# A change to a kernel

A Trainium2 kernel in raw Bass. Each change is traced through the code before it is run; then its result is given, and at the end why.

## The inputs

The reference program's inputs, by name, type and shape:

~~~text
L0_attn_a_x: float32 [4, 1024, 128]
L0_attn_a_Wq: float32 [128, 128]
L0_attn_a_bq: float32 [128]
L0_attn_a_Wk: float32 [128, 128]
L0_attn_a_bk: float32 [128]
L0_attn_a_Wv: float32 [128, 128]
L0_attn_a_bv: float32 [128]
L0_attn_a_Wo: float32 [128, 128]
L0_attn_a_bo: float32 [128]
L0_attn_a_layerscale: float32 [128]
L0_attn_b_Wq: float32 [128, 1024]
L0_attn_b_Wk: float32 [128, 1024]
L0_attn_b_Wv: float32 [128, 1024]
L0_attn_b_Wo: float32 [1024, 128]
L0_ffn_ln_g: float32 [128]
L0_ffn_ln_b: float32 [128]
L0_ffn_router_w: float32 [128, 8]
L0_ffn_eg: float32 [8, 128]
L0_ffn_eb: float32 [8, 128]
L0_ffn_W1: float32 [8, 128, 512]
L0_ffn_b1: float32 [8, 512]
L0_ffn_W2: float32 [8, 128, 512]
L0_ffn_b2: float32 [8, 512]
L0_ffn_Wo: float32 [8, 512, 128]
L0_ffn_bo: float32 [8, 128]
~~~

## The kernel

This version passes the check below. Parts that the changes do not touch are left out, as marked.

~~~python
import math
from contextlib import ExitStack
import concourse.bass as bass
from concourse import mybir
F32 = mybir.dt.float32
F32R = mybir.dt.float32r
ALU = mybir.AluOpType
ACT = mybir.ActivationFunctionType
AX = mybir.AxisListType.X
P = 128
D = 128
BATCH = 4
SEQ = 1024
TPB = SEQ // P
TILES = BATCH * TPB
HALF = 512
# ... lines 17 to 23 left out
class Chain:
# ... lines 25 to 33 left out
    def mark(self, ins):
        ins.then_inc(self.sem, 1)
        self.k += 1
        return self.base + self.k
    def wait(self, value):
        self.eng.wait_ge(self.sem, value)
# ... lines 40 to 45 left out
class Norm:
    def __init__(self, sb, shared, rows, calls, ways=1):
# ... lines 48 to 51 left out
        self.before = shared.norms
# ... lines 53 to 57 left out
    def centre(self, dve, chain, src, dst, n, call, way=0):
        sums, mean, shape = self.sums[way], self.mean[way], list(src.shape)
        chain.link(dve.tensor_reduce(self.wide(sums, n, shape)[0], src, AX, ALU.add))
        chain.link(dve.tensor_scalar(mean[:, 0:n], sums[:, 0:n], 1.0 / D, None, ALU.mult))
        dve.tensor_tensor(dst, src, self.wide(mean, n, shape)[1], ALU.subtract).then_inc(self.centred, 1)
    def square(self, act, dst, n, call, way=0):
        act.wait_ge(self.centred, self.before + call + 1)
        sq = self.sq[way][:, 0:n * D]
        sq = sq.rearrange("p (n d) -> p n d", d=D) if len(dst.shape) == 3 else sq.rearrange("p (a b d) -> p a b d", b=dst.shape[2], d=D)
        act.activation(sq, dst, ACT.Square).then_inc(self.squared, 1)
    def variance(self, dve, chain, n, call, way=0, gain=1.0, add=EPS):
        dve.wait_ge(self.squared, self.before + call + 1)
        chain.link(dve.tensor_reduce(self.sums[way][:, 0:n], self.sq[way][:, 0:n * D].rearrange("p (n d) -> p n d", d=D), AX, ALU.add))
        dve.tensor_scalar(self.var[way][:, 0:n], self.sums[way][:, 0:n], gain / D, add, ALU.mult, ALU.add).then_inc(self.var_ready, 1)
# ... lines 72 to 74 left out
    def scale(self, dve, chain, dst, n, call, way=0):
# ... lines 76 to 78 left out
        chain.link(dve.tensor_tensor(mean, rstd, rstd, ALU.mult))
        chain.link(dve.tensor_tensor(sums, mean, var, ALU.mult))
        chain.link(dve.tensor_scalar(mean, sums, -0.5, 1.5, ALU.mult, ALU.add))
        chain.link(dve.tensor_tensor(rstd, rstd, mean, ALU.mult))
        return dve.tensor_tensor(dst, dst, self.wide(self.rstd[way], n, list(dst.shape))[1], ALU.mult)
SQUARE_AT, ROOT_AT, FOLD_AT = 8, 11, 13
def sigmoid_attention(nc, X, ident, w, folded, shared):
    with ExitStack() as ctx:
        sb = lambda name, shape, dt=F32: ctx.enter_context(nc.sbuf_tensor("a_" + name, shape, dt))
        bank = lambda name: ctx.enter_context(nc.psum_tensor("a_" + name, [P, HALF], F32))
        sem = lambda name: ctx.enter_context(nc.semaphore("a_" + name))
# ... lines 90 to 98 left out
        hT = sb("hT", [P, SEQ])
        qkv = [sb(f"qkv{i}", [P, TPB, 3, D]) for i in range(2)]
        qkT = [sb(f"qkT{i}", [P, 2, SEQ]) for i in range(2)]
        AT = sb("AT", [P, 3, HALF])
        oT = sb("oT", [P, SEQ])
# ... lines 104 to 106 left out
        score = [bank(f"score{i}") for i in range(2)]
        acc = [bank(f"acc{i}") for i in range(2)]
        proj = [bank(f"proj{i}") for i in range(2)]
        loaded = sem("loaded")
# ... lines 111 to 119 left out
        scored = sem("scored")
# ... lines 121 to 125 left out
        with nc.allow_non_contiguous_dma("small vectors, once"), nc.Block() as block:
            @block.sync
            def _(sp):
                for i, name in enumerate(("Wq", "Wk", "Wv", "Wo")):
                    sp.dma_start(wnat[:, i, :], w["L0_attn_a_" + name]).then_inc(loaded, 16)
                for i, name in enumerate(("bq", "bk", "bv")):
                    sp.dma_start(bqkv[:, i, :], w["L0_attn_a_" + name].partition_broadcast(P)).then_inc(loaded, 16)
                sp.dma_start(bo[:], w["L0_attn_a_bo"].partition_broadcast(P)).then_inc(loaded, 16)
                sp.dma_start(ls[:], w["L0_attn_a_layerscale"].partition_broadcast(P)).then_inc(loaded, 16)
# ... lines 135 to 140 left out
            def _(pe):
                def turn_tokens(b):
                    pe.wait_ge(hn_ready, b + 1)
                    for g in range(2):
                        for j in range(4):
                            last = pe.transpose(ring[g][:, j * P:(j + 1) * P], hn[:, 4 * g + j, :], ident[:])
                        last.then_inc(turned, 1)
# ... lines 148 to 154 left out
                def turn_qk(b, g):
# ... lines 156 to 159 left out
                    for j in range(4):
                        last = pe.transpose(ring[g % 2][:, j * P:(j + 1) * P], qkv[b % 2][:, 4 * (g % 2) + j, g // 2, :], ident[:])
                    last.then_inc(turned, 1)
                def scores(b, u):
# ... lines 164 to 166 left out
                    pe.matmul(score[u % 2][:], qkT[b % 2][:, 1, t * P:(t + 1) * P], qkT[b % 2][:, 0, h * HALF:(h + 1) * HALF],
                              start=True, stop=True).then_inc(scored, 1)
# ... lines 169 to 177 left out
                pe.wait_ge(loaded, 9 * 16)
                for i in range(4):
                    last = pe.transpose(ring[0][:, i * P:(i + 1) * P], wnat[:, i, :], ident[:])
                last.then_inc(w_turned, 1)
# ... lines 182 to 184 left out
                for b in range(BATCH):
                    pe.wait_ge(evac, 6 * b + 6)
                    scores(b, 0)
                    for u in range(2 * TPB):
                        if u + 1 < 2 * TPB:
                            scores(b, u + 1)
# ... lines 191 to 201 left out
                    for h in range(2):
                        pe.wait_ge(o_ready, 2 * b + h + 1)
                        for j in range(4):
                            last = pe.matmul(proj[h][:, j * D:(j + 1) * D], oT[:, (4 * h + j) * P:(4 * h + j + 1) * P],
                                             wT[:, 3, :], start=True, stop=True)
                        last.then_inc(proj_done, 1)
            @block.scalar
            def _(act):
                def copy_tokens(b):
                    for g in range(2):
                        act.wait_ge(turned, 6 * b + g + 1)
                        act.activation(hT[:, g * HALF:(g + 1) * HALF], ring[g][:], ACT.Copy).then_inc(evac, 1)
                def copy_qk(b, g):
                    act.wait_ge(turned, 6 * b + 3 + g)
                    act.activation(qkT[b % 2][:, g // 2, (g % 2) * HALF:(g % 2 + 1) * HALF], ring[g % 2][:], ACT.Copy).then_inc(evac, 1)
# ... lines 217 to 235 left out
                for b in range(BATCH):
                    clear.act(act, b)
                    for u in range(2 * TPB):
                        act.wait_ge(scored, 16 * b + u + 1)
                        if u >= 3:
                            act.wait_ge(pv_done, 16 * b + u - 2)
                        act.activation(AT[:, u % 3, :], score[u % 2][:], ACT.Sigmoid, bias=neg_log[:],
                                       scale=1.0 / math.sqrt(D)).then_inc(attn_ready, 1)
                        if b + 1 < BATCH:
                            beside(b + 1, u)
                    for h in range(2):
                        act.wait_ge(pv_done, 16 * b + 15 + h)
                        act.activation(oT[:, h * HALF:(h + 1) * HALF], acc[h][:], ACT.Copy).then_inc(o_ready, 1)
                clear.act_end(act)
            @block.vector
            def _(dve):
# ... lines 252 to 260 left out
                def norms(b):
                    qk, more = qkv[b % 2][:, :, 0:2, :], b + 1 < BATCH
                    norm.centre(dve, chain, qk, qk, 2 * TPB, 2 * b + 1, 0)
# ... lines 264 to 268 left out
                    norm.scale(dve, chain, qk, 2 * TPB, 2 * b + 1, 0).then_inc(qk_ready, 1)
                    if more:
                        norm.scale(dve, chain, hn[:], TPB, 2 * b + 2, 1).then_inc(hn_ready, 1)
                def update(b):
                    for h in range(2):
# ... lines 274 to 277 left out
                        chain.link(dve.tensor_tensor(upd[:, h], upd[:, h], wide(ls), ALU.mult))
                        dve.tensor_tensor(Xh, Xh, upd[:, h], ALU.add).then_inc(proj_taken, 1)
                dve.memset(neg_log[:], -math.log(float(SEQ))).then_inc(consts, 1)
                norm.centre(dve, chain, tokens(0), hn[:], TPB, 0, 1)
                norm.variance(dve, chain, TPB, 0, 1)
                norm.scale(dve, chain, hn[:], TPB, 0, 1).then_inc(hn_ready, 1)
                dve.wait_ge(loaded, 9 * 16)
# ... lines 285 to 298 left out
EXPERTS = 8
HIDDEN = 512
HC = HIDDEN // P
ROWS = 512
BLOCKS = (2 * BATCH * SEQ - EXPERTS) // ROWS + EXPERTS
MOST = BATCH * SEQ // ROWS
PLACES = EXPERTS * MOST + 1
CLAMP = 10000.0
class ExpertWeights:
    def __init__(self, nc):
        dram = lambda name, shape: nc.dram_tensor(name, shape, F32, kind="Internal").ap()
# ... lines 310 to 326 left out
class Fold:
    def __init__(self, sb, sem, w, folded):
# ... lines 329 to 334 left out
        self.vec_loaded, self.made, self.scaled, self.bias_ready = (sem("fold_" + n) for n in ("vec_loaded", "made", "scaled", "bias_ready"))
        self.loaded, self.stored = ([sem(f"fold_{n}{i}") for i in range(2)] for n in ("loaded", "stored"))
        self.VECTORS = 16 * (2 + 2 * EXPERTS)
    def sync(self, sp):
        def load(e):
            for a, name in enumerate(("W1", "W2")):
                sp.dma_start(self.wbuf[e % 2][:, a, :], self.w["L0_ffn_" + name][e, :, :]).then_inc(self.loaded[e % 2], 16)
        sp.dma_start(self.eg[:], self.w["L0_ffn_eg"].rearrange("e d -> d e")).then_inc(self.vec_loaded, 16)
        sp.dma_start(self.eb[:], self.w["L0_ffn_eb"].rearrange("e d -> d e")).then_inc(self.vec_loaded, 16)
        for a, name in enumerate(("b1", "b2")):
# ... lines 345 to 358 left out
    def pool(self, pool):
        pool.wait_ge(self.vec_loaded, self.VECTORS)
        for e in range(EXPERTS):
            pool.wait_ge(self.loaded[e % 2], 32 * (e // 2 + 1))
            if e >= 2:
                pool.wait_ge(self.stored[e % 2], 32 * (e // 2))
            pool.tensor_tensor(self.wg[e % 2][:], self.wbuf[e % 2][:],
                               self.eg[:, e:e + 1].unsqueeze(2).to_broadcast([P, 2, HIDDEN]), ALU.mult).then_inc(self.scaled, 1)
    def tensor(self, pe, e, bank):
        if e == 0:
            pe.wait_ge(self.vec_loaded, self.VECTORS)
        pe.wait_ge(self.loaded[e % 2], 32 * (e // 2 + 1))
        for a in range(2):
            for c in range(HC):
                last = pe.matmul(bank[:, a * HC + c:a * HC + c + 1], self.wbuf[e % 2][:, a, c * P:(c + 1) * P],
                                 self.eb[:, e:e + 1], start=True, stop=True)
        last.then_inc(self.made, 1)
    def vector(self, dve, chain, e, bank):
# ... lines 377 to 381 left out
        dve.wait_ge(self.made, e + 1)
        chain.link(dve.tensor_tensor(bout[:, 0:2, :].rearrange("p a c -> p (a c)"), bank[:, 0:2 * HC], self.b12[:, e, :], ALU.add))
        dve.tensor_scalar(bout[:, 2, :], bout[:, 1, :], -1.0, -20.0, ALU.mult, ALU.add)
        dve.tensor_scalar(bout[:, 3, :], bout[:, 1, :], -1.0, 20.0, ALU.mult, ALU.add).then_inc(self.bias_ready, 1)
# ... lines 386 to 391 left out
        sb = lambda name, shape, dt=F32: ctx.enter_context(nc.sbuf_tensor(tag + name, shape, dt))
# ... lines 393 to 395 left out
def sort_tokens(nc, X, ident, w, slots, gates, blocks, sorted_rows, shared, tag):
    E8 = EXPERTS
    HT = 2 * TPB
    with ExitStack() as ctx:
        sb = lambda name, shape, dt=F32: ctx.enter_context(nc.sbuf_tensor(tag + name, shape, dt))
        bank = lambda name: ctx.enter_context(nc.psum_tensor(tag + name, [P, HALF], F32))
        sem = lambda name: ctx.enter_context(nc.semaphore(tag + name))
# ... lines 403 to 408 left out
        xfT = [sb(f"xfT{i}", [P, SEQ]) for i in range(2)]
        tri = sb("tri", [P, E8, E8])
        before = sb("before", [P, P])
# ... lines 412 to 439 left out
        (loaded, normed, gained, xf_ready, turned, evac, routed, consts, picked_ready, counted, gap_ready, exp_ready,
         slots_ready, moved) = (sem(n) for n in ("loaded", "normed", "gained", "xf_ready", "turned", "evac", "routed", "consts",
# ... lines 442 to 444 left out
        with nc.Block() as block:
            @block.sync
            def _(sp):
                sp.dma_start(gain[:], w["L0_ffn_ln_g"].partition_broadcast(P)).then_inc(loaded, 16)
                sp.dma_start(shift[:], w["L0_ffn_ln_b"].partition_broadcast(P)).then_inc(loaded, 16)
                sp.dma_start(rw[:], w["L0_ffn_router_w"]).then_inc(loaded, 16)
            @block.gpsimd
            def _(pool):
# ... lines 453 to 463 left out
                pool.iota(origin[:], pattern=[[BATCH * SEQ, E8]], **imprecise).then_inc(consts, 1)
                pool.wait_ge(loaded, 48)
                wide = lambda t: t[:].unsqueeze(1).to_broadcast([P, TPB, D])
                def gain_and_bias(b):
                    pool.wait_ge(normed, b + 1)
                    pool.tensor_tensor(xn[b % 2][:], xn[b % 2][:], wide(gain), ALU.mult).then_inc(gained, 1)
# ... lines 470 to 489 left out
            def _(pe):
                pe.wait_ge(loaded, 48)
                for b in range(BATCH):
                    way = b % 2
                    pe.wait_ge(xf_ready, b + 1)
                    for g in range(2):
                        for t in range(4):
                            last = pe.transpose(turn[2 * way + g][:, t * P:(t + 1) * P], xn[way][:, 4 * g + t, :], ident[:])
                        last.then_inc(turned, 1)
                    pe.wait_ge(evac, 2 * b + 2)
                    for t in range(TPB):
                        last = pe.matmul(lg[way][:, t * EXPERTS:(t + 1) * EXPERTS], xfT[way][:, t * P:(t + 1) * P], rw[:], start=True, stop=True)
                    last.then_inc(routed, 1)
# ... lines 503 to 511 left out
            def _(act):
                for j in range(BATCH // 2):
# ... lines 514 to 517 left out
                    for way in range(2):
                        b = 2 * j + way
                        for g in range(2):
                            act.wait_ge(turned, 2 * b + g + 1)
                            act.activation(xfT[way][:, g * HALF:(g + 1) * HALF], turn[2 * way + g][:], ACT.Copy).then_inc(evac, 1)
# ... lines 523 to 528 left out
            def _(dve):
                chain = Chain(dve, shared)
                link, tt, ts = chain.link, dve.tensor_tensor, dve.tensor_scalar
                def route(j):
                    tiles = [slice((2 * j + way) * TPB, (2 * j + way + 1) * TPB) for way in range(2)]
# ... lines 534 to 539 left out
                    for way in range(2):
                        norm.scale(dve, chain, xn[way][:], TPB, 4 * j + way, way).then_inc(normed, 1)
# ... lines 542 to 546 left out
                    for way in range(2):
                        link(norm.scale(dve, chain, zall[:, tiles[way], :], TPB, 4 * j + 2 + way, way))
# ... lines 549 to 551 left out
                def find_rows(j):
                    T = slice(j * HT, (j + 1) * HT)
# ... lines 554 to 557 left out
                    link(tt(cmp2[:], cmp2[:], tri[:].unsqueeze(1).to_broadcast(full), ALU.mult))
                    link(tt(cmp[:], cmp[:], cmp2[:], ALU.add))
                    link(dve.tensor_reduce(rank[:], cmp[:], AX, ALU.add))
# ... lines 561 to 566 left out
                    link(dve.tensor_tensor_scan(flat(prefix), flat(first_zero), flat(per_tile), 0.0, ALU.mult, ALU.add))
                    link(tt(place[j + 1][:].unsqueeze(2), place[j][:].unsqueeze(2), prefix[:, :, HT - 1:HT], ALU.add))
                    link(tt(prefix[:], prefix[:], per_tile[:], ALU.subtract))
                    link(tt(prefix[:], prefix[:], place[j][:].unsqueeze(2).to_broadcast([P, E8, HT]), ALU.add))
                    link(tt(pos[:], within[:, 0:HT * E8].rearrange("p (n e) -> p n e", e=E8), prefix[:].rearrange("p e n -> p n e"), ALU.add))
                    for k in range(2):
                        link(tt(work[:, T, :], pos[:], picked[:, k, T], ALU.mult))
                        link(dve.tensor_reduce(slot_f[:, k, :], work[:, T, :], AX, ALU.add))
# ... lines 575 to 583 left out
                link(tt(work[:], logits[:], picked[:, 1], ALU.mult))
                link(dve.tensor_reduce(top[:, 1, :], work[:], AX, ALU.add))
                link(dve.tensor_reduce(top[:, 0, :], logits[:], AX, ALU.max))
                tt(top[:, 2, :], top[:, 1, :], top[:, 0, :], ALU.subtract).then_inc(gap_ready, 1)
# ... lines 588 to 590 left out
                link(tt(gates[:, 1, :], gates[:, 0, :], top[:, 3, :], ALU.mult))
                link(tt(total[:], place[2][:], origin[:], ALU.subtract))
                link(tt(cmp3[:], total[:].unsqueeze(2).to_broadcast([P, E8, MOST]), counts_to[:], ALU.is_gt))
                link(dve.tensor_reduce(blocks_of[:], cmp3[:], AX, ALU.add))
                link(dve.tensor_tensor_scan(block_end[:], all_one[:], blocks_of[:], 0.0, ALU.mult, ALU.add))
# ... lines 596 to 598 left out
                link(dve.tensor_reduce(owner[:], ended[:], AX, ALU.add))
                link(tt(ends[:], ended[:], end, ALU.mult))
                link(dve.tensor_reduce(first[:], ends[:], AX, ALU.max))
                link(tt(first[:], block_no[:], first[:], ALU.subtract))
                link(dve.tensor_copy(blocks[:, 0, :], owner[:]))
                link(ts(owner[:], owner[:], float(MOST), None, ALU.mult))
# ... lines 605 to 607 left out
def run_experts(nc, ident, w, folded, blocks, shared, tag):
    QB = ROWS // P
    TURN_AT = 0
    with ExitStack() as ctx:
        sb = lambda name, shape, dt=F32: ctx.enter_context(nc.sbuf_tensor(tag + name, shape, dt))
        bank = lambda name: ctx.enter_context(nc.psum_tensor(tag + name, [P, HALF], F32))
        sem = lambda name: ctx.enter_context(nc.semaphore(tag + name))
# ... lines 615 to 629 left out
        py = [bank(f"py{i}") for i in range(2)]
# ... lines 631 to 643 left out
        with nc.Block() as block:
            @block.sync
            def _(sp):
# ... lines 647 to 657 left out
                def step(j, t, par):
                    known = isinstance(t, int)
# ... lines 660 to 687 left out
            def _(pe):
                def up(t, par, c):
                    n = HC * t + c
                    if not (isinstance(n, int) and n < 2):
# ... lines 692 to 694 left out
                def down(j, t, par, q):
                    if q == 0:
                        pe.wait_ge(down_loaded[par], 32 * (j + 1))
                        pe.wait_ge(hT_ready, HC * (t + 1))
                        if not (isinstance(t, int) and t < 2):
                            pe.wait_ge(y_ready, t - 1)
                    for c in range(HC):
                        last = pe.matmul(py[par][:, q * D:(q + 1) * D], hT[par][:, c, q * P:(q + 1) * P], wo[par][:, c, :],
                                         start=c == 0, stop=c == HC - 1)
                    if q == QB - 1:
                        last.then_inc(down_done, 1)
                def turn_rows(j, t, par):
                    pe.wait_ge(z_loaded[par], 16 * (j + 1))
                    for q in range(QB):
                        last = pe.transpose(turn[:, q * P:(q + 1) * P], z[par][:, q, :], ident[:])
                    last.then_inc(turned, 1)
                def step(j, t, par):
                    pe.wait_ge(up_loaded[par], 32 * (j + 1))
                    pe.wait_ge(zT_ready, t + 1)
                    for c in range(HC):
                        up(t, par, c)
                        if c == 0 and not (isinstance(t, int) and t < 2):
                            down(j - 1, t - 2, par, QB - 1)
                        if c > 0 and not (isinstance(t, int) and t == 0):
# ... lines 719 to 727 left out
            def _(act):
                def tokens(t, par):
                    act.wait_ge(turned, t + 1)
                    act.activation(zT[par][:], turn[:], ACT.Copy).then_inc(zT_ready, 1)
# ... lines 732 to 740 left out
            def _(dve):
                chain = Chain(dve, shared)
                def finish(j, t, par):
                    dve.wait_ge(down_done, t + 1)
                    if not isinstance(t, int) or t >= 2:
# ... lines 746 to 755 left out
                def step(j, t, par):
                    for c in range(HC):
                        if c < HC - 1:
                            clip_x2(j, t, par, c + 1)
                        elif not (isinstance(t, int) and t == BLOCKS - 1):
                            clip_x2(j + par, t + 1, 1 - par, 0)
                        product(t, par, c)
                        if c == 1 and not (isinstance(t, int) and t < 2):
                            finish(j - 1, t - 2, par)
                def product(t, par, c):
                    dve.wait_ge(act_ready, HC * t + c + 1)
                    dve.wait_ge(up_done, HC * t + c + 1)
                    dve.scalar_tensor_tensor(hid[c % 2][:], p1[c % 2][:], bias[par][:, 0, c:c + 1], act2[c % 2][:],
                                             ALU.add, ALU.mult).then_inc(x1_taken, 1)
                    dve.wait_ge(x1_taken, HC * t + c + 1)
                    if not (isinstance(t, int) and t < 2) and c == 0:
# ... lines 772 to 787 left out
class Combine:
# ... lines 789 to 805 left out
    def vector(self, dve, X, m):
        for i in range(self.DEPTH):
# ... lines 808 to 811 left out
            dve.scalar_tensor_tensor(X[:, n, :], self.rows[i][:], self.choices.gates[:, k, n:n + 1], X[:, n, :],
                                     ALU.mult, ALU.add).then_inc(self.added, 1)
def combine_and_store(nc, X, choices, folded, out):
    with ExitStack() as ctx:
        sb = lambda name, shape, dt=F32: ctx.enter_context(nc.sbuf_tensor("c_" + name, shape, dt))
        sem = lambda name: ctx.enter_context(nc.semaphore("c_" + name))
# ... lines 818 to 834 left out
HEADS = 16
HD = 64
KV_BLOCK = 64
NB = SEQ // KV_BLOCK
PAIRS = BATCH * HEADS // 2
QT = 2
GT = 2 * QT
GPP = TPB // QT
LAG = 3
BIG = 3.0e38
def head_inputs(nc, X, ident, hT_dram, choices, folded, shared, tag):
    with ExitStack() as ctx:
        sb = lambda name, shape, dt=F32: ctx.enter_context(nc.sbuf_tensor(tag + name, shape, dt))
        sem = lambda name: ctx.enter_context(nc.semaphore(tag + name))
# ... lines 849 to 851 left out
        hT = [sb(f"hT{i}", [P, SEQ]) for i in range(2)]
        ring = [ctx.enter_context(nc.psum_tensor(f"{tag}ring{i}", [P, HALF], F32)) for i in range(4)]
        hn_ready, turned, evac, stored0, stored1 = (sem(n) for n in ("hn_ready", "turned", "evac", "stored0", "stored1"))
        stored = (stored0, stored1)
        with nc.Block() as block:
# ... lines 857 to 860 left out
            def _(dve):
                chain = Chain(dve, shared)
                turns = TPB // combine.PER
                for b in range(BATCH + 1):
                    for turn in range(turns):
# ... lines 866 to 870 left out
                            if n >= 2:
                                dve.wait_ge(evac, 2 * (n - 1))
                                dve.wait_ge(stored[way], 16 * (n // 2))
                            norm.centre(dve, chain, X[:, n * TPB:(n + 1) * TPB, :], hn[way][:], TPB, n, way)
                        if n >= 0 and turn == 1:
                            norm.variance(dve, chain, TPB, n, way)
                        if n >= 0 and turn == 2:
                            norm.scale(dve, chain, hn[way][:], TPB, n, way).then_inc(hn_ready, 1)
                chain.close()
            @block.scalar
            def _(act):
                for n in range(BATCH):
                    way = n % 2
                    norm.square(act, hn[way][:], TPB, n, way)
                    norm.root(act, TPB, n, way)
                    for g in range(2):
                        act.wait_ge(turned, 2 * n + g + 1)
                        act.activation(hT[way][:, g * HALF:(g + 1) * HALF], ring[2 * way + g][:], ACT.Copy).then_inc(evac, 1)
            @block.tensor
            def _(pe):
                for n in range(BATCH):
                    way = n % 2
                    pe.wait_ge(hn_ready, n + 1)
                    for g in range(2):
                        for t in range(4):
                            last = pe.transpose(ring[2 * way + g][:, t * P:(t + 1) * P], hn[way][:, 4 * g + t, :], ident[:])
                        last.then_inc(turned, 1)
            @block.sync
            def _(sp):
                for n in range(BATCH):
                    sp.wait_ge(evac, 2 * (n + 1))
                    sp.dma_start(hT_dram[:, n * SEQ:(n + 1) * SEQ], hT[n % 2][:]).then_inc(stored[n % 2], 16)
                for way in range(2):
                    sp.wait_ge(stored[way], 16 * (BATCH // 2))
def block_softmax_attention(nc, X, ident, w, choices, folded, shared):
    hT_dram = nc.dram_tensor("b_hT", [D, BATCH * SEQ], F32, kind="Internal").ap()
    head_inputs(nc, X, ident, hT_dram, choices, folded, shared, "bh_")
    with ExitStack() as ctx:
        sb = lambda name, shape, dt=F32: ctx.enter_context(nc.sbuf_tensor("b_" + name, shape, dt))
        psum = lambda name, cols: ctx.enter_context(nc.psum_tensor("b_" + name, [P, cols], F32))
# ... lines 911 to 922 stand in the diff
        bsum = [sb(f"bsum{i}", [P, GT, NB]) for i in range(2)]
        neg_m = [sb(f"neg_m{i}", [P, GT]) for i in range(2)]
        run_max = sb("run_max", [P, GT, NB])
        run_sum = sb("run_sum", [P, GT, NB])
        drop = sb("drop", [P, GT, NB])
        rise = sb("rise", [P, GT, NB])
        inv_l = sb("inv_l", [P, GT, NB])
        weight = [sb(f"weight{i}", [P, GT, NB]) for i in range(2)]
        first_low = sb("first_low", [P, GT, NB])
        first_zero = sb("first_zero", [P, GT, NB])
        last_one = sb("last_one", [P, GT, NB])
        pT = [[sb(f"pT{k}{h}", [P, HALF]) for h in range(2)] for k in range(GT)]
        oT = [sb(f"oT{i}", [P, QT * P]) for i in range(2)]
        score = [psum(f"score{i}", SEQ) for i in range(2)]
        turn = [psum(f"turn{i}", HALF) for i in range(2)]
        acc = psum("acc", HALF)
# ... lines 939 to 949 stand in the diff
            for r in range(8):
                slot(0, r, True, r >= LAG)
            with eng.Fori(1, PAIRS // 2) as j:
                for r in range(8):
                    slot(j, r, True, True)
            for r in range(LAG + 1):
                slot(PAIRS // 2, r, False, r < LAG)
        groups = 4 * PAIRS
        def projected(j, r, k, scores):
            if k >= 2 and scores:
                rr, n = r, k - 2
            else:
                return None
            i, par = 2 * j + rr // GPP + 1, (rr // GPP + 1) % 2
            return {0: None, 1: ("qk", i, par, n), 2: ("qk", i, par, 2 + n), 3: ("v", i, par, n)}[rr % GPP]
# ... lines 965 to 971 stand in the diff
                    return (b * SEQ, hp * P) if isinstance(i, int) else (sp.snap(b * SEQ), sp.snap(hp * P))
                def load(par, token, column):
# ... lines 974 to 1013 stand in the diff
                def misc_free():
                    if last_use[0]:
                        pe.wait_ge(*last_use[0])
                def qk_proj(i, par, u):
                    kind, h = u // 2, u % 2
                    misc_free()
                    if u == 0:
                        pe.wait_ge(loaded, 64 * (i + 1))
                    pe.matmul(misc[:], wqkv[par][:, kind, :], hb[par][:, h * HALF:(h + 1) * HALF],
                              start=True, stop=True).then_inc(qk_made, 1)
                    last_use[0] = (qk_taken, 4 * i + u + 1)
                def v_proj(i, par, h):
                    misc_free()
                    for t in range(4):
                        last = pe.matmul(misc[:, t * P:(t + 1) * P], hb[par][:, (4 * h + t) * P:(4 * h + t + 1) * P],
                                         wqkv[par][:, 2, :], start=True, stop=True)
                    last.then_inc(v_made, 1)
                    last_use[0] = (v_taken, 2 * i + h + 1)
                def pv(g, r, kp):
                    par = (r // GPP) % 2
                    pe.wait_ge(evac, 8 * g + 2 * kp + 2)
                    if kp == 0:
                        if not (isinstance(g, int) and g == 0):
                            pe.wait_ge(o_ready, g)
                        pe.wait_ge(v_taken, 2 * (g // GPP) + 2)
                    for kk in range(2):
                        for h in range(2):
                            kt = 2 * kp + kk
                            last = pe.matmul(acc[h * HD:(h + 1) * HD, 0:QT * P], V[par][:, kt, h * HD:(h + 1) * HD],
                                             pT[kp][h][:, kk * QT * P:(kk + 1) * QT * P],
                                             start=kt == 0, stop=kt == TPB - 1)
                    last.then_inc(pv_done, 1)
                def slot(j, r, scores, finish):
                    sl, par = 8 * j + r, r // GPP
# ... lines 1048 to 1066 stand in the diff
                            for h in range(2):
                                if before or k > 0:
                                    pe.wait_ge(evac, 8 * g + 2 * k + h - 1)
# ... lines 1070 to 1076 stand in the diff
                            pv(g - 1, (gr - 1) % 8, 2)
                            pv(g - 1, (gr - 1) % 8, 3)
                        if k == 2 and finish:
                            pv(g, gr, 0)
                            pv(g, gr, 1)
                        if k == 1 and before:
                            misc_free()
                            pe.wait_ge(o_ready, g)
                            hp = ((g - 1) // GPP) % (HEADS // 2)
                            for q in range(QT):
                                last = pe.matmul(misc[:, q * D:(q + 1) * D], oT[(gr - 1) % 2][:, q * P:(q + 1) * P],
                                                 wo[:, bass.ds(hp, 1), :].rearrange("p a d -> p (a d)"), start=True, stop=True)
                            last.then_inc(wo_done, 1)
                            last_use[0] = (wo_taken, g)
                        if k >= 2 and scores:
                            i, nxt = 2 * j + par, (par + 1) % 2
                            if r % GPP == 1:
                                qk_proj(i + 1, nxt, k - 2)
                            if r % GPP == 2:
                                qk_proj(i + 1, nxt, k)
                            if r % GPP == 3:
                                v_proj(i + 1, nxt, k - 2)
                for u in range(4):
                    qk_proj(0, 0, u)
                for h in range(2):
                    v_proj(0, 0, h)
                pe.wait_ge(wo_loaded, 16)
                for r in range(8):
                    slot(0, r, True, r >= LAG)
                with pe.Fori(1, PAIRS // 2) as j:
                    last_use[0] = (v_taken, 4 * j + 2)
                    for r in range(8):
                        slot(j, r, True, True)
                last_use[0] = (v_taken, 2 * PAIRS + 2)
                for r in range(LAG + 1):
# ... lines 1112 to 1124 stand in the diff
                        act.wait_ge(pv_done, 16 * (i - 1))
                    act.activation(V[par][:, 4 * h:4 * h + 4, :].rearrange("p t e -> p (t e)"), misc[:], ACT.Copy).then_inc(v_taken, 1)
                def slot(j, r, scores, finish):
                    sl = 8 * j + r
                    g, gr = sl - LAG, (r - LAG) % 8
                    before = not (isinstance(sl, int) and sl <= LAG)
                    for k in range(GT):
                        if k == 1 and before:
                            act.wait_ge(pv_done, 4 * g)
                            act.activation(oT[(gr - 1) % 2][:], acc[:, 0:QT * P], ACT.Copy).then_inc(o_ready, 1)
                        if finish:
                            for h in range(2):
                                act.wait_ge(turned, 8 * g + 2 * k + h + 1)
                                if before:
                                    act.wait_ge(pv_done, 4 * g + k - 3)
# ... lines 1140 to 1146 stand in the diff
                            act.wait_ge(max_ready, 4 * sl + k + 1)
                            if k == 0 and not (isinstance(sl, int) and sl < 4):
                                act.wait_ge(turned, 8 * (sl - 3))
                            act.activation(prob[r % 4][k][:], score[k % 2][:], ACT.Exp,
                                           bias=neg_m[r % 2][:, k:k + 1]).then_inc(prob_ready, 1)
                        if k == 0 and not (isinstance(sl, int) and sl == 0) and (scores or r == 0):
# ... lines 1153 to 1171 stand in the diff
                                      ALU.add).then_inc(sum_ready, 1)
                def slot(j, r, scores, finish):
                    sl = 8 * j + r
                    g, gr = sl - LAG, (r - LAG) % 8
                    first = isinstance(sl, int) and sl == 0
                    before = not (isinstance(sl, int) and sl <= LAG)
# ... lines 1178 to 1195 stand in the diff
                            gap = chain.mark(dve.tensor_tensor(run_max[:], run_max[:], neg_m[nr % 2][:].unsqueeze(2).to_broadcast([P, GT, NB]), ALU.add))
                            dve.wait_ge(sum_ready, 4 * n + 4)
                            sums = chain.mark(dve.tensor_tensor_scan(flat(run_sum), flat(first_zero), flat(bsum[nr % 2]), 0.0, ALU.mult, ALU.add))
                            chain.wait(gap)
                            dve.tensor_scalar(flat(drop), flat(run_max), -80.0, None, ALU.max).then_inc(drop_ready, 1)
                        if k == 1 and before:
                            q = (gr - 1) % GPP
                            b = (g - 1) // (4 * HEADS // 2)
                            Xq = X[:, bass.ds(b * TPB + q * QT, QT), :]
                            dve.wait_ge(wo_done, g)
                            dve.tensor_tensor(Xq, misc[:, 0:QT * D].rearrange("p (q d) -> p q d", d=D), Xq, ALU.add).then_inc(wo_taken, 1)
                        if k == 1 and rest:
                            chain.wait(scaled_sums)
                            l_i = chain.mark(dve.tensor_scalar(flat(run_sum), flat(inv_l), 1.0, None, ALU.max))
                        if k > 0 and scores:
                            block_sums(sl, r, k - 1)
                        if k == 1 and rest:
                            chain.wait(l_i)
                            inverse = chain.mark(dve.reciprocal(flat(inv_l), flat(run_sum)))
                            if not (isinstance(sl, int) and sl < 3 and scores):
                                dve.wait_ge(scaled, 4 * n - 4)
# ... lines 1217 to 1233 stand in the diff
                with dve.Fori(1, PAIRS // 2) as j:
                    chain.enter_from(j, 1, 8 * links)
                    for r in range(8):
                        slot(j, r, True, True)
                chain.leave(PAIRS // 2 - 1)
                for r in range(LAG + 1):
                    slot(PAIRS // 2, r, False, r < LAG)
                chain.close()
            @block.gpsimd
            def _(pool):
                def weigh(n, r, k):
                    pool.wait_ge(weight_ready, n + 1)
                    tile = prob[r % 4][k][:].rearrange("p (n c) -> p n c", c=KV_BLOCK)
                    pool.tensor_tensor(tile, tile, weight[r % 2][:, k, :].unsqueeze(2).to_broadcast([P, NB, KV_BLOCK]),
                                       ALU.mult).then_inc(scaled, 1)
                def slot(j, r, scores, finish):
                    sl = 8 * j + r
                    for k in range(GT):
                        if (scores or r == 0) and not (isinstance(sl, int) and sl == 0):
                            weigh(sl - 1, (r - 1) % 8, k)
                slots(pool, slot)
def program(nc, w, out):
    with ExitStack() as ctx:
        X = ctx.enter_context(nc.sbuf_tensor("X", [P, TILES, D], F32))
        ident = ctx.enter_context(nc.sbuf_tensor("ident", [P, P], F32))
        shared = Shared(lambda name: ctx.enter_context(nc.semaphore(name)))
        x_loaded = ctx.enter_context(nc.semaphore("x_loaded"))
        ident_made = ctx.enter_context(nc.semaphore("ident_made"))
        tiles = lambda t: t.rearrange("b (n p) d -> p (b n) d", p=P)
        with nc.Block() as block:
            @block.sync
            def _(sp):
                sp.dma_start(X[:], tiles(w["L0_attn_a_x"])).then_inc(x_loaded, 16)
                sp.wait_ge(x_loaded, 16)
            @block.gpsimd
            def _(pool):
                pool.memset(ident[:], 0.0).then_inc(ident_made, 1)
                pool.wait_ge(ident_made, 1)
                pool.affine_select(out=ident[:], in_=ident[:], compare_op=ALU.not_equal, fill=1.0, base=0,
                                   pattern=[[-1, P]], channel_multiplier=1).then_inc(ident_made, 1)
# ... lines 1274 to 1285 left out
def kernel(**inputs):
# ... lines 1287 to 1291 left out
    for name in INPUTS:
        arrays["in_" + name] = np.ascontiguousarray(inputs[name])
        w[name] = nc.dram_tensor("in_" + name, arrays["in_" + name].shape, F32, kind="ExternalInput").ap()
    out = nc.dram_tensor("out_0", arrays["in_L0_attn_a_x"].shape, F32, kind="ExternalOutput").ap()
# ... lines 1296 to 1298 left out
~~~

## The check

Each version is built for the chip and then run in the instruction-level simulator with its race detector on. The run must end, and the outputs must be finite and agree with the reference within bounds. A version can fail by a data race, a semaphore race, a deadlock, NaN or inf, wrong values, a read of memory that it has not written, or a refusal by the build. The simulator fills memory that was never written with NaN and refuses most reads of bytes that still belong to an earlier tile. The race detector takes semaphore waits and drains, with what follows from them, as order. Queue order serves between TensorE's matmuls and transposes, except in the row-tile case below; on another engine it does not order a compute instruction's write after an earlier compute instruction's read, whatever the distance. It also counts as data races, when nothing orders them, two engines on one PSUM bank and 32-partition quadrant, reads included; two matmuls from different row tiles of one tiling mode into one bank and quadrant; and two Pool instructions in which different Q7 cores both read or both write the same 16 partitions, the cores being counted from each operand's start partition. A wait on an engine's compute instruction covers its earlier compute instructions. Most reads of SBUF or PSUM bytes last written under another tensor's name are refused, padding included.

## Change 1, to the kernel above

~~~diff
--- before.py
+++ after.py
@@ -911,12 +911,9 @@
         sem = lambda name: ctx.enter_context(nc.semaphore("b_" + name))
         hb = [sb(f"hb{i}", [P, SEQ]) for i in range(2)]
         wqkv = [sb(f"wqkv{i}", [P, 3, P]) for i in range(2)]
-        QS = [[sb(f"QS{i}{h}", [P, SEQ], F32R) for h in range(2)] for i in range(2)]
-        KH = [[sb(f"KH{i}{h}", [P, SEQ], F32R) for h in range(2)] for i in range(2)]
-        KL = [[sb(f"KL{i}{h}", [P, SEQ], F32R) for h in range(2)] for i in range(2)]
+        Q = [sb(f"Q{i}", [P, SEQ]) for i in range(2)]
+        K = [sb(f"K{i}", [P, SEQ]) for i in range(2)]
         V = [sb(f"V{i}", [P, TPB, P]) for i in range(2)]
-        parts = {"q": (sb("q_high", [P, SEQ], F32R), sb("q_low", [P, SEQ], F32R)),
-                 "k": (sb("k_high", [P, SEQ], F32R), sb("k_low", [P, SEQ], F32R))}
         wo = sb("wo", [P, HEADS // 2, D])
         prob = [[sb(f"prob{i}{t}", [P, SEQ]) for t in range(GT)] for i in range(4)]
         bmax = [sb(f"bmax{i}", [P, GT, NB]) for i in range(2)]
@@ -939,11 +936,11 @@
         misc = psum("misc", HALF)
         names = ("wo_loaded", "loaded", "scored", "max_ready", "prob_ready", "sum_ready", "drop_ready", "rise_ready",
                  "weight_ready", "scaled", "turned", "evac", "pv_done", "o_ready", "wo_done", "wo_taken",
-                 "qk_made", "high_ready", "qk_taken", "q_dealt", "k_dealt", "v_made", "v_taken")
+                 "qk_made", "qk_taken", "v_made", "v_taken")
         s = {n: sem(n) for n in names}
         (wo_loaded, loaded, scored, max_ready, prob_ready, sum_ready, drop_ready, rise_ready,
          weight_ready, scaled, turned, evac, pv_done, o_ready, wo_done, wo_taken,
-         qk_made, high_ready, qk_taken, q_dealt, k_dealt, v_made, v_taken) = (s[n] for n in names)
+         qk_made, qk_taken, v_made, v_taken) = (s[n] for n in names)
         flat = lambda t: t[:].rearrange("p t n -> p (t n)")
         Wq, Wk, Wv, Wo = (w["L0_attn_b_" + n] for n in ("Wq", "Wk", "Wv", "Wo"))
         def slots(eng, slot):
@@ -965,7 +962,6 @@
         with nc.Block() as block:
             @block.sync
             def _(sp):
-                raw = lambda ap: ap.bitcast(F32)
                 sp.dma_start(wo[:], Wo.rearrange("(c p) d -> p c d", p=P)).then_inc(wo_loaded, 16)
                 def places(i):
                     b, hp = (i % PAIRS) // (HEADS // 2), i % (HEADS // 2)
@@ -974,40 +970,20 @@
                     sp.dma_start(hb[par][:], hT_dram[:, bass.ds(token, SEQ)]).then_inc(loaded, 16)
                     for a, W in enumerate((Wq, Wk, Wv)):
                         sp.dma_start(wqkv[par][:, a, :], W[:, bass.ds(column, P)]).then_inc(loaded, 16)
-                def deal(kind, par):
-                    high, low = parts[kind]
-                    for h in range(2):
-                        mine = slice(h * HD, (h + 1) * HD)
-                        if kind == "q":
-                            sp.dma_start(raw(QS[par][h][0:HD, :]), raw(high[mine, :])).then_inc(q_dealt, 16)
-                            sp.dma_start(raw(QS[par][h][HD:P, :]), raw(low[mine, :])).then_inc(q_dealt, 16)
-                        else:
-                            for part, dst in ((high, KH), (low, KL)):
-                                sp.dma_start(raw(dst[par][h][0:HD, :]), raw(part[mine, :])).then_inc(k_dealt, 16)
-                                sp.dma_start(raw(dst[par][h][HD:P, :]), raw(part[mine, :])).then_inc(k_dealt, 16)
                 load(0, *places(0))
-                sp.wait_ge(qk_taken, 2)
-                deal("q", 0)
-                sp.wait_ge(qk_taken, 4)
-                deal("k", 0)
                 def pair(i, c):
                     par, at = (c + 1) % 2, places(i + 1)
                     fixed = lambda v: v if isinstance(v, int) else sp.snap(v)
-                    v_before, q_parts, k_parts = (fixed(v) for v in (2 * i, 4 * i + 6, 4 * i + 8))
+                    v_before = fixed(2 * i)
                     if c == 1 or not isinstance(i, int):
                         sp.wait_ge(v_made, v_before)
                     load(par, *at)
-                    sp.wait_ge(qk_taken, q_parts)
-                    deal("q", par)
-                    sp.wait_ge(qk_taken, k_parts)
-                    deal("k", par)
                 for c in range(2):
                     pair(c, c)
                 with sp.Fori(1, PAIRS // 2) as j:
                     for c in range(2):
                         pair(2 * j + c, c)
-                sp.wait_ge(q_dealt, 64 * (PAIRS + 1))
-                sp.wait_ge(k_dealt, 128 * (PAIRS + 1))
+                sp.wait_ge(loaded, 64 * (PAIRS + 1))
             @block.tensor
             def _(pe):
                 last_use = [None]
@@ -1048,19 +1024,18 @@
                     g, gr = sl - LAG, (r - LAG) % 8
                     before = not (isinstance(sl, int) and sl <= LAG)
                     for k in range(GT):
-                        if scores:
-                            h, q = k // QT, (r % GPP) * QT + k % QT
+                        if scores and k % 2 == 0:
+                            q = (r % GPP) * QT + k // 2
                             if k == 0:
-                                i = 2 * j + par
-                                pe.wait_ge(q_dealt, 64 * (i + 1))
-                                pe.wait_ge(k_dealt, 128 * (i + 1))
-                            if not (isinstance(sl, int) and sl == 0 and k < 2):
-                                pe.wait_ge(prob_ready, 4 * sl + k - 1)
+                                pe.wait_ge(qk_taken, 4 * (2 * j + par) + 4)
+                            if not (isinstance(sl, int) and sl == 0 and k == 0):
+                                pe.wait_ge(prob_ready, 4 * sl + k)
                             for c in range(2):
-                                for n, Kx in enumerate((KH, KL)):
-                                    last = pe.matmul(score[k % 2][:, c * HALF:(c + 1) * HALF], QS[par][h][:, q * P:(q + 1) * P],
-                                                     Kx[par][h][:, c * HALF:(c + 1) * HALF], start=n == 0, stop=n == 1)
-                            last.then_inc(scored, 1)
+                                for h in range(2):
+                                    mine = slice(h * HD, (h + 1) * HD)
+                                    last = pe.matmul(score[h][:, c * HALF:(c + 1) * HALF], Q[par][mine, q * P:(q + 1) * P],
+                                                     K[par][mine, c * HALF:(c + 1) * HALF], start=True, stop=True)
+                            last.then_inc(scored, 2)
                         if finish:
                             if k == 0:
                                 pe.wait_ge(scaled, 4 * g + 4)
@@ -1070,7 +1045,7 @@
                                 for kk in range(2):
                                     for q in range(QT):
                                         last = pe.transpose(turn[h][:, (kk * QT + q) * P:(kk * QT + q + 1) * P],
-                                                            prob[gr % 4][h * QT + q][:, (2 * k + kk) * P:(2 * k + kk + 1) * P],
+                                                            prob[gr % 4][2 * q + h][:, (2 * k + kk) * P:(2 * k + kk + 1) * P],
                                                             ident[:])
                                 last.then_inc(turned, 1)
                         if k == 0 and before:
@@ -1112,13 +1087,11 @@
                     slot(PAIRS // 2, r, False, r < LAG)
             @block.scalar
             def _(act):
-                def high(i, u):
+                def qk_copy(i, par, u):
                     kind, h = "qk"[u // 2], u % 2
                     act.wait_ge(qk_made, 4 * i + u + 1)
-                    if not (isinstance(i, int) and i == 0):
-                        act.wait_ge(q_dealt if kind == "q" else k_dealt, (64 if kind == "q" else 128) * i)
-                    act.activation(parts[kind][0][:, h * HALF:(h + 1) * HALF], misc[:], ACT.Copy,
-                                   scale=HD ** -0.5 if kind == "q" else 1.0).then_inc(high_ready, 1)
+                    act.activation((Q if kind == "q" else K)[par][:, h * HALF:(h + 1) * HALF], misc[:], ACT.Copy,
+                                   scale=HD ** -0.5 if kind == "q" else 1.0).then_inc(qk_taken, 1)
                 def v_copy(i, par, h, clear):
                     act.wait_ge(v_made, 2 * i + h + 1)
                     if clear:
@@ -1140,7 +1113,7 @@
                                 act.activation(pT[k][h][:], turn[h][:], ACT.Copy).then_inc(evac, 1)
                         made = projected(j, r, k, scores)
                         if made and made[0] == "qk":
-                            high(made[1], made[3])
+                            qk_copy(*made[1:])
                         if made and made[0] == "v":
                             v_copy(*made[1:], clear=not (isinstance(made[1], int) and made[1] < 2))
                         if scores:
@@ -1153,19 +1126,13 @@
                             act.wait_ge(drop_ready, sl)
                             act.activation(flat(rise), flat(drop), ACT.Exp, scale=-1.0).then_inc(rise_ready, 1)
                 for u in range(4):
-                    high(0, u)
+                    qk_copy(0, 0, u)
                 for h in range(2):
                     v_copy(0, 0, h, False)
                 slots(act, slot)
             @block.vector
             def _(dve):
                 chain = Chain(dve, shared)
-                def low(i, u):
-                    kind, h = "qk"[u // 2], u % 2
-                    hi, lo = (t[:, h * HALF:(h + 1) * HALF] for t in parts[kind])
-                    dve.wait_ge(high_ready, 4 * i + u + 1)
-                    dve.scalar_tensor_tensor(lo, misc[:], HD ** -0.5 if kind == "q" else 1.0, hi.bitcast(F32),
-                                             ALU.mult, ALU.subtract).then_inc(qk_taken, 1)
                 def block_sums(n, r, k):
                     dve.wait_ge(prob_ready, 4 * n + k + 1)
                     dve.tensor_reduce(bsum[r % 2][:, k, :], prob[r % 4][k][:].rearrange("p (n c) -> p n c", c=KV_BLOCK), AX,
@@ -1178,18 +1145,18 @@
                     rest = not first and (scores or r == 0)
                     n, nr = sl - 1, (r - 1) % 8
                     for k in range(GT):
-                        if scores:
-                            dve.wait_ge(scored, 4 * sl + k + 1)
-                            maxima = chain.mark(dve.tensor_reduce(bmax[r % 2][:, k, :], score[k % 2][:].rearrange("p (n c) -> p n c", c=KV_BLOCK), AX, ALU.max))
+                        if scores and k % 2 == 0:
+                            dve.wait_ge(scored, 4 * sl + k + 2)
+                            maxima = [chain.mark(dve.tensor_reduce(bmax[r % 2][:, k + t, :], score[t][:].rearrange("p (n c) -> p n c", c=KV_BLOCK), AX, ALU.max)) for t in range(2)]
+                            for t in range(2):
+                                chain.wait(maxima[t])
+                                dve.tensor_reduce(neg_m[r % 2][:, k + t:k + t + 1], bmax[r % 2][:, k + t, :], AX, ALU.max, negate=True).then_inc(max_ready, 1)
                         if k == 0 and rest:
                             m_i = chain.mark(dve.tensor_tensor_scan(flat(run_max), flat(first_low), flat(bmax[nr % 2]), 0.0, ALU.add, ALU.max))
                         if k == 1 and rest:
                             dve.wait_ge(rise_ready, n + 1)
                             chain.wait(sums)
                             scaled_sums = chain.mark(dve.tensor_tensor(flat(inv_l), flat(rise), flat(run_sum), ALU.mult))
-                        if scores:
-                            chain.wait(maxima)
-                            dve.tensor_reduce(neg_m[r % 2][:, k:k + 1], bmax[r % 2][:, k, :], AX, ALU.max, negate=True).then_inc(max_ready, 1)
                         if k == 0 and rest:
                             block_sums(n, nr, GT - 1)
                             chain.wait(m_i)
@@ -1217,17 +1184,12 @@
                             chain.wait(inverse)
                             dve.tensor_tensor_scan(flat(weight[nr % 2])[:, ::-1], flat(last_one)[:, ::-1], flat(inv_l)[:, ::-1], 0.0,
                                                    ALU.max, ALU.mult).then_inc(weight_ready, 1)
-                        made = projected(j, r, k, scores)
-                        if made and made[0] == "qk":
-                            low(made[1], made[3])
                 chain.link(dve.memset(first_low[:], 0.0))
                 chain.link(dve.memset(first_low[:, :, 0:1], -BIG))
                 chain.link(dve.memset(first_zero[:], 1.0))
                 chain.link(dve.memset(first_zero[:, :, 0:1], 0.0))
                 chain.link(dve.memset(last_one[:], 0.0))
                 chain.link(dve.memset(last_one[:, :, NB - 1:NB], 1.0))
-                for u in range(4):
-                    low(0, u)
                 links = GT + 6
                 for r in range(8):
                     slot(0, r, True, r >= LAG)
~~~

### Trace

1. Hunks in order.
   - Buffers: QS, KH, KL and `parts` go; `Q[i]`, `K[i]` of [P, SEQ] F32 arrive.
   - Names: `high_ready`, `q_dealt`, `k_dealt` leave.
   - SP: `deal` goes, with all its calls and the `qk_taken` waits around them. `load` is now preceded only by `v_made`; the closing wait becomes `loaded`.
   - PE: scores are issued at k = 0 and 2 for two heads, from partition halves of Q and K into `score[h]`; `scored` rises by 2. Transposes read `prob[..][2 * q + h]`.
   - ACT: `high` becomes `qk_copy` into Q or K, incrementing `qk_taken`.
   - DVE: `low` goes; maxima and `neg_m` are made in twos at even k.

2. Buffers. 12 tiles of QS, KH, KL and 4 of parts give way to 4 tiles of 4 KiB, so space shrinks. Who writes Q and K before the first score? `qk_copy(0, 0, u)` for u = 0..3 writes both halves of `Q[0]` and `K[0]`, and PE waits `qk_taken, 4 * (2 * j + par) + 4`, that is 4 for pair 0, 8 for pair 1, 16 for pair 3. Four copies per pair, so the counts agree.

3. Can `qk_copy` overwrite a Q still being read? The copy for pair i+1 fills the parity of pair i-1. It waits `qk_made, 4 * i + u + 1`, an increment from PE projections issued in pair i at r % GPP == 1 and 2, after every score of pair i-1. A wait on an engine's compute instruction covers its earlier compute instructions, so the overwrite is ordered.

4. Row tiles. `Q[par][mine, ...]` starts at partition 0 or 64, 64 rows each: two row tiles. Head 0 always goes to `score[0]`, head 1 to `score[1]`, each two separate banks. The Trainium skill forbids different row tiles in one bank at once; these never share one. Contraction over 64 rows is done whole, with `start=True, stop=True`. The start partitions 0 and 64 are among those the skill lists for tiles.

5. Score reuse. At k = 0 PE waits `prob_ready` 4*sl, all of the previous slot; at k = 2 it waits 4*sl+2, the two exps of this slot's first pair. Each exp waited on `max_ready`, and the first of these follows both maxima on DVE. So ACT never reads a score bank beside DVE, and PE overwrites neither early. `scored` goes 4*sl+2 then 4*sl+4; DVE asks 4*sl+k+2 with k = 0, 2. These match. An increment of 2 on a matmul differs from the skill's remark that compute semaphores rise by 1; whether a builder check refuses it is not stated there.

6. Index meaning. Tile k is now query k//2, head k%2. The transposes take `2 * q + h` into `turn[h]`, and maxima write `k + t` from `score[t]`. Consistent through weight and prob, which are per k.

7. DVE order. Are `bmax` and `neg_m` safe? The earlier scan of `bmax[r % 2]` was followed by `chain.wait(m_i)` one slot before. `gap` reads `neg_m[nr % 2]` after `block_sums(n, nr, GT - 1)`, whose `prob_ready` 4n+4 implies `max_ready` 4n+4. Marks per slot stay at 4 + 6, so `links = GT + 6` holds.

8. Deadlock, middle slot. PE k=2 needs exps 0 and 1; exp 1 needs `turned` for k=1, given on PE at k=1, and `max_ready` 4*sl+2, given on DVE at k=0. DVE k=1 waits `wo_done` g, issued on PE at k=1 after `o_ready` g, from ACT at k=1 before exp 1. PE's projection at k=2 precedes ACT's copy there, and the one at k=3 waits on that copy. No cycle appears.

9. `misc`. `last_use` is `(qk_taken, 4 * i + u + 1)`, now incremented by ACT as the sole reader of a q/k projection. The next write into the bank waits for it. Closed.

10. SP, with the removed waits. Formerly `load(0, ...)` was followed by waits for `qk_taken` 2 and 4, and those copies followed PE's `pe.wait_ge(loaded, 64 * (i + 1))`. So the second load could only begin once the first had landed. What holds it now? The sequence is `load(0, *places(0))`, then `pair(0, 0)`: c is 0 and i is an int, so `sp.wait_ge(v_made, v_before)` is skipped, and `load(1, *places(1))` is issued at once. Eight DMAs are in flight, each adding 16 to one semaphore, `loaded`: a total of 128.

11. PE's first projection waits `loaded` >= 64. The Trainium skill says each DMA's increments come from engines finishing independently, that completion is not in order between DMAs, and that two transfers in flight on one semaphore let a wait pass on the later one's counts. Here 64 can be met with, say, the four DMAs of pair 1's `hb[1]` and `wqkv[1]` contributing while `wqkv[0][:, 0, :]` has not landed. The projection then reads `wqkv[0]` and `hb[0]` unordered with their DMA writes.

12. Later trips. `pair(1, 1)` waits `v_made` 2, which follows only `loaded` >= 64, then issues load 2. Load 1 need not have landed, and PE's wait for 128 can be met partly by load 2. In the loop, i = 2j + c: `v_made` 2i shows pair i-1 projected, hence loads up to i-1 only; load i may still be in flight beside load i+1. The fault recurs for every pair. Overwriting hb itself is safe: `v_made` 2i covers the last reads of that parity.

13. The last SP wait, `loaded` at 64 * (PAIRS + 1), equals the total of all loads and closes.

14. Weighing. The scores, indices, banks and DVE order hold. The throttle on the loads vanished with `deal`, and the very first `loaded` wait at 64 can be satisfied by mixed increments of loads 0 and 1. That is a semaphore race on any schedule a detector examines, and it is met before any score. The resulting unordered read of hb or wqkv is the same fault seen as a data race, ranked second; a refusal of the increment by 2 is a small remainder. The forecast is a semaphore race.

Verdict before the run: it fails with a semaphore race (chance of passing: 6 in 100).

### Result

The version failed with a semaphore race.

~~~text
SemaphoreRace: PE (I-4176) waits for semaphore $176 b_loaded >= 64, which can be met by SP (I-4106) (incremented it to 16), SP (I-4107) (incremented it to 32), SP (I-4108) (incremented it to 48), SP (I-4109) (incremented it to 64) and also by SP (I-4110) (incremented it to 80), SP (I-4111) (incremented it to 96), SP (I-4112) (incremented it to 112), SP (I-4113) (incremented it to 128): on hardware the wait may pass after either.
~~~

## Trying a fix

Step 10 found it, with steps 11 and 12: PE's `pe.wait_ge(loaded, 64 * (i + 1))`, here >= 64, can be met by load 0's I-4106 to I-4109 or by load 1's I-4110 to I-4113. Each load must start only after the earlier loads' full count.

~~~diff
--- before.py
+++ after.py
@@ -975,7 +975,8 @@
                     par, at = (c + 1) % 2, places(i + 1)
                     fixed = lambda v: v if isinstance(v, int) else sp.snap(v)
-                    v_before = fixed(2 * i)
+                    v_before, loads_before = (fixed(v) for v in (2 * i, 64 * i + 64))
                     if c == 1 or not isinstance(i, int):
                         sp.wait_ge(v_made, v_before)
+                    sp.wait_ge(loaded, loads_before)
                     load(par, *at)
                 for c in range(2):
~~~

Before load i+1 SP now waits for 64 * (i + 1), exactly what loads 0 to i add, so increments that PE's wait did not count come after those it counted. The wait needs only DMAs already issued and adds no cycle; `v_made` still guards the overwrite. One snapped value joins `v_before`, fewer than before the change. The remaining risk is a second fault hidden in the new score pairs, whose banks and counts recount cleanly. Chance of passing: 88 in 100.

The patched version passed the check.

The run confirms that waiting for the earlier loads' count before each load removes the race; the patched version was not run on a chip. The patch cures the fault and gives up the overlap of load i+1 with load i. "Each load must start only after the earlier loads' full count" is too strong: one semaphore per parity, with matching counts, would also separate the increments and keep that overlap.

## Why change 1 failed

Here, where every increment is a DMA's, a wait for a count is safe from an increment that it did not count only when that increment is ordered after the wait or after the increments that it counted. This is how semaphore waits are judged. In the passing kernel the `qk_taken` waits around `deal` gave that order: each followed a projection that had itself waited on `loaded`.

A chip could be harmed too. The DMA page of the Trainium skill says engines finish independently and that two DMAs in flight on one semaphore let a wait pass early. PE could then read `hb[0]` or `wqkv[0]` before it has landed (not run).

The trace in hindsight. The forecast was right. Step 10 decided it by listing the waits lost with `deal` and finding that `pair(0, 0)` skips `v_made`; step 11 gave the mixed increments at 64. The unordered projection read named in steps 11 and 14 has the same root. Step 12's claim for later pairs follows from the code, but the failing run stopped at the first wait and did not test it. The patched version keeps `then_inc(scored, 2)` and passed, which settles step 5's doubt about a builder refusal, and also the simulator's view of the bank, chain and deadlock checks in steps 4, 7 and 8.

To carry over. When a change removes work from a DMA-issuing queue, check whether the waits removed with it also kept successive loads on one semaphore from being in flight together, beginning with the first trip, where a remaining wait may be skipped.
